# A change to a kernel

A Trainium2 kernel in raw Bass. Each change is traced through the code before it is run; then its result is given, and at the end why.

## The inputs

From the reference program:

~~~python
kernel_name = 'mk_macaron_d1_jaxref_r2_87d737'
~~~

The reference program's inputs, by name, type and shape:

~~~text
L0_attn_x: float32 [2, 4096, 512]
L0_attn_Wq: float32 [512, 512]
L0_attn_Wk: float32 [512, 512]
L0_attn_Wv: float32 [512, 512]
L0_attn_Wo: float32 [512, 512]
L0_attn_bo: float32 [512]
L0_ffn_attn_mask: bool [2048, 2048]
L0_ffn_Wg: float32 [512, 16]
L0_ffn_Wq: float32 [16, 512, 64]
L0_ffn_bq: float32 [16, 64]
L0_ffn_Wkv: float32 [16, 512, 128]
L0_ffn_bkv: float32 [16, 128]
L0_ffn_Wo: float32 [16, 64, 512]
L0_ffn_bo: float32 [512]
L0_ffn_ln_g: float32 [512]
L0_ffn_ln_b: float32 [512]
~~~

## The kernel

This version passes the check below. Parts that the changes do not touch are left out, as marked.

~~~python
from contextlib import ExitStack
import concourse.bass as bass
from concourse import mybir
P = 128
BATCH, LEN, E = 2, 4096, 512
H, D = 16, 32
QUADS = P // D
GROUPS = E // P
C = 128
CHUNKS = LEN // C
DA = D + 1
TOK = BATCH * C
EPS = 1e-5
# ... lines 14 to 25 left out
HI, LO = 0, 1
# ... lines 27 to 33 left out
class Signal:
    def __init__(self, sem, per, by=1, base=0):
        self.sem, self.per, self.by, self.base = sem, per, by, base
    def upto(self, i, k=0):
        return self.sem, self.at(i, k)
    def at(self, i, k=0):
        return i * (self.per * self.by) + (self.base + self.by * (k + 1))
def build(nc, x, Wq, Wk, Wv, Wo, attn_bo, ln_g, ln_b, out):
    with ExitStack() as ctx:
# ... lines 43 to 48 left out
        def sig(name, per, by=1, base=0):
            return Signal(sem(name), per, by, base)
# ... lines 51 to 56 left out
        neg_half = sb("neg_half", [P, BATCH])
# ... lines 58 to 78 left out
        stat2 = sb("stat2", [P, BATCH, 2])
        var0 = sb("var0", [P, BATCH])
        var1 = sb("var1", [P, BATCH])
        var2 = sb("var2", [P, BATCH])
        rstd0 = sb("rstd0", [P, BATCH])
        rstd1 = sb("rstd1", [P, BATCH])
        rstd2 = sb("rstd2", [P, BATCH])
# ... lines 86 to 95 left out
        AM = sb("AM", [P, 4, E])
        A = sb("A", [P, BATCH, 2, GROUPS, E], F16)
# ... lines 98 to 109 left out
        Y = sb("Y", [P, BATCH, E])
# ... lines 111 to 140 left out
        stat2_raw, stat2_done = sig("stat2_raw", 2), sig("stat2_done", 2)
        var0_done, var1_done, var2_done = sig("var0_done", 1), sig("var1_done", 1), sig("var2_done", 1)
        neg_mean_done, offset1_done = sig("neg_mean_done", 1), sig("offset1_done", 1)
        rstd0_done, rstd1_done, rstd2_done = sig("rstd0_done", 1), sig("rstd1_done", 1), sig("rstd2_done", 1)
        x1bo_done = sig("x1bo_done", 1)
        g0_done, g2_done = sig("g0_done", 2), sig("g2_done", 2)
# ... lines 147 to 150 left out
        k_filled, k_exp, k_relu = sig("k_filled", 2), sig("k_exp", 2), sig("k_relu", 2)
        k_phi, k_hi, k_lo, k_spread = sig("k_phi", 2), sig("k_hi", 2), sig("k_lo", 2), sig("k_spread", 2)
        v_filled, v_hi, v_lo = sig("v_filled", 2), sig("v_hi", 2), sig("v_lo", 2)
        x_turned = [sig(f"x_turned{b}", 1, 16) for b in range(BATCH)]
        q_turned = [sig(f"q_turned{b}", 1, 16) for b in range(BATCH)]
        k_turned = [sig(f"k_turned{b}", 1, 16) for b in range(BATCH)]
        attn_turned = [sig(f"attn_turned{b}", 1, 16) for b in range(BATCH)]
# ... lines 158 to 163 stand in the diff
        s_added, s_hi, s_lo = sig("s_added", 2), sig("s_hi", 2), sig("s_lo", 2)
        attn_hi, attn_lo = sig("attn_hi", 2), sig("attn_lo", 2)
        out_filled, x2_done = sig("out_filled", 2), sig("x2_done", 2)
        x2_gained, y_done = sig("x2_gained", 2), sig("y_done", 2)
        y_stored = sig("y_stored", 1, 16)
        steps = CHUNKS
# ... lines 170 to 175 left out
        class Step:
# ... lines 177 to 179 left out
            def chunk(self, ahead):
                return self.t * 2 + (self.r + ahead)
# ... lines 182 to 185 left out
            def has(self, ahead):
                return not self.number or 0 <= self.chunk(ahead) < steps
            def before(self):
                if self.number and self.chunk(0) == -1:
                    return Step(0, steps + 2)
                return Step(self.t, self.r - 1)
        def run(eng, body):
            for s in range(1, 4):
                body(Step(0, s))
# ... lines 195 to 201 stand in the diff
        passed = {e: sem(f"passed_{e}") for e in ("sp", "pool", "dve", "act")}
        def stand(eng, name):
            eng.sem_inc(passed[name], 1)
        block = ctx.enter_context(nc.Block())
        @block.sync
        def _(sp):
            def load_x(i):
                sp.dma_start(X[:, i], x[:, i * C:(i + 1) * C, :].rearrange("b p e -> p b e")).then_inc(x_loaded[i], 16)
            load_x(0)
            sp.dma_start(gain[:], ln_g.rearrange("(a n) -> a n", a=1).to_broadcast([P, E])).then_inc(gain_loaded, 16)
            sp.dma_start(shift[:], ln_b.rearrange("(a n) -> a n", a=1).to_broadcast([P, E])).then_inc(shift_loaded, 16)
            for m in W_ORDER:
                sp.dma_start(wnat[m], weights[m].rearrange("(c p) e -> p c e", p=P)).then_inc(w_loaded[m], 16)
            sp.dma_start(obias[:], attn_bo.rearrange("(a n) -> a n", a=1).to_broadcast([P, E])).then_inc(obias_loaded, 16)
            load_x(1)
            def ops(st):
                s, n, f, back = st.chunk(0), st.chunk(1), st.chunk(2), st.chunk(-1)
                PROJECT, ATTEND, FRONT, FINISH = st.has(1), st.has(0), st.has(2), st.has(-1)
                class Ops:
                    def turn_x(b):
                        if not FRONT:
                            return
                        if PROJECT:
                            sp.wait_ge(*v_filled.upto(n, b))
                            stand(sp, "sp")
                        sp.wait_ge(*x_lo.upto(f, b))
# ... lines 228 to 230 left out
                    def turn_k(b):
                        if not PROJECT:
                            return
                        if FINISH:
                            sp.wait_ge(*sc_filled.upto(back, 4 * b + 3))
                            stand(sp, "sp")
                        sp.wait_ge(*k_lo.upto(n, b))
# ... lines 238 to 242 left out
                    def turn_q(b):
# ... lines 244 to 252 left out
                        sp.wait_ge(*q_spread.upto(n, b))
# ... lines 254 to 256 left out
                    def turn_attn(b):
                        if not ATTEND:
                            return
                        if FINISH:
                            sp.wait_ge(*out_filled.upto(back, b))
                            stand(sp, "sp")
                        sp.wait_ge(*attn_lo.upto(s, b))
# ... lines 264 to 277 left out
            def opening():
                early, first, second = ops(Step(0, -2)), ops(Step(0, -1)), ops(Step(0, 0))
                early.turn_x(0)
                early.turn_x(1)
                first.turn_q(0)
                first.turn_k(0)
                first.turn_x(0)
                first.turn_q(1)
                first.turn_x(1)
                first.turn_k(1)
# ... lines 288 to 294 stand in the diff
            count = [0]
            def link(ins):
                count[0] += 1
                ins.then_inc(pool_step, 1)
                pool.wait_ge(pool_step, count[0])
            g.memset(neg_half[:], -0.5)
# ... lines 301 to 311 left out
            def ops(st):
                s, n, f, back = st.chunk(0), st.chunk(1), st.chunk(2), st.chunk(-1)
                PROJECT, ATTEND, FRONT, FINISH = st.has(1), st.has(0), st.has(2), st.has(-1)
                class Ops:
                    def x1_bias():
# ... lines 317 to 321 left out
                        if FINISH:
                            pool.wait_ge(*x2_done.upto(back, 1))
                        g.tensor_tensor(X1BO[:, st.parity(1)], X1[:],
                                        obias[:].unsqueeze(1).to_broadcast([P, BATCH, E]), ALU.add).then_inc(x1bo_done.sem, 1)
                    def rstd0_of_x():
# ... lines 327 to 332 left out
                        g.tensor_scalar(var0[:], stat0[:, :, 1], 1.0 + EPS, EPS * EPS, ALU.mult, ALU.add).then_inc(var0_done.sem, 1)
                        pool.wait_ge(*var0_done.upto(f))
                        g.tensor_tensor(rstd0[:], var0[:], neg_half[:], ALU.pow).then_inc(rstd0_done.sem, 1)
                    def rstd1_of_x1():
# ... lines 337 to 343 left out
                        g.tensor_scalar(var1[:], stat1[:, :, 1], 1.0, EPS, ALU.mult, ALU.add).then_inc(var1_done.sem, 1)
                        g.tensor_tensor(neg_mean[:], stat1[:, :, 0], minus_one[:], ALU.mult).then_inc(neg_mean_done.sem, 1)
                        pool.wait_ge(*var1_done.upto(f))
                        g.tensor_tensor(rstd1[:], var1[:], neg_half[:], ALU.pow).then_inc(rstd1_done.sem, 1)
                        pool.wait_ge(*neg_mean_done.upto(f))
                        pool.wait_ge(*rstd1_done.upto(f))
                        g.tensor_tensor(offset1[:], neg_mean[:], rstd1[:], ALU.mult).then_inc(offset1_done.sem, 1)
                    def rstd2_of_x2():
                        if not FINISH:
                            return
                        if st.has(-2):
                            pool.wait_ge(*g2_done.upto(st.chunk(-2), 1))
                        pool.wait_ge(*stat2_done.upto(back, 1))
                        stand(pool, "pool")
# ... lines 358 to 365 stand in the diff
                        stand(pool, "pool")
                        am = AM[:, k % 4].rearrange("p (h q) -> p h q", h=QUADS)
                        g.affine_select(out=am, in_=am, compare_op=ALU.is_ge, fill=0.0, base=0,
                                        pattern=[[0, QUADS], [1, C]], channel_multiplier=-1).then_inc(sc_cut.sem, 1)
                    def split_a(b, hg):
# ... lines 371 to 376 stand in the diff
                        if not PROJECT:
                            return
                        pool.wait_ge(*k_hi.upto(n, b))
                        stand(pool, "pool")
                        hi = KN[st.parity(1)][:, b]
                        g.tensor_copy(hi[:, :, K_HI + 1:SLOTS], hi[:, :, K_HI].unsqueeze(2).to_broadcast([P, H, 2, D])).then_inc(k_spread.sem, 1)
                    def spread_q(b):
                        if not PROJECT:
                            return
                        pool.wait_ge(*q_hi.upto(n, b))
                        stand(pool, "pool")
                        g.tensor_copy(QN[:, b, :, Q_LAST], QN[:, b, :, Q_HI]).then_inc(q_spread.sem, 1)
                    def split_s(b):
                        if not (ATTEND and PROJECT):
                            return
                        pool.wait_ge(*s_hi.upto(s, b))
                        pool.wait_ge(*av_filled.upto(s, 2 * b + 1))
                        stand(pool, "pool")
                        g.tensor_tensor(SS[:, b], S[:, b], SC_HI[:, b], ALU.subtract).then_inc(s_lo.sem, 1)
# ... lines 396 to 420 left out
            def opening():
# ... lines 422 to 434 left out
                second.cut(0, 1)
                second.split_a(0, 1)
                second.split_a(0, 2)
                second.cut(0, 3)
                second.split_a(0, 3)
                second.spread_k(0)
                second.cut(1, 1)
# ... lines 442 to 447 stand in the diff
            def square(j, c):
                m = W_ORDER[j]
                act.wait_ge(w_loaded[m], 16)
                if j or c:
                    act.wait_ge(w_summed, j * GROUPS + c)
                a.activation(wsq, wnat[m][:, c], ACT.Square, accum_out=sumsq[:, m, c:c + 1]).then_inc(w_summed, 1)
            def w_half(j, c):
# ... lines 455 to 457 left out
                a.activation(wT[m][:, HI, c], W_BANKS[k][:], ACT.Copy, scale=w_scale[:, m:m + 1]).then_inc(wT_hi, 1)
            def ops(st):
                s, n, f, back = st.chunk(0), st.chunk(1), st.chunk(2), st.chunk(-1)
                PROJECT, ATTEND, FRONT, FINISH = st.has(1), st.has(0), st.has(2), st.has(-1)
                class Ops:
                    def next_x():
# ... lines 464 to 467 left out
                        start = st.chunk(4) * C
                        a.dma_start(X[:, st.parity(4)], x[:, bass.ds(start, C), :].rearrange("b p e -> p b e")).then_inc(x_loaded[st.parity(4)], 16)
                    def store_y():
                        if not FINISH:
                            return
# ... lines 473 to 478 stand in the diff
                        act.wait_ge(*rstd0_done.upto(f))
                        if not PROJECT:
                            act.wait_ge(gain_scaled, 1)
                        else:
                            act.wait_ge(*x_lo.upto(n, b))
                        a.activation(TP[b][:], gain[:], ACT.Identity, bias=1.0, scale=rstd0[:, b:b + 1]).then_inc(g0_done.sem, 1)
# ... lines 485 to 491 stand in the diff
                            act.wait_ge(*x_lo.upto(n, b))
                        else:
                            act.wait_ge(*attn_lo.upto(back, b))
                        a.activation(TP[b][:], gain[:], ACT.Identity, bias=1.0, scale=rstd2[:, b:b + 1]).then_inc(g2_done.sem, 1)
                    def normalise(b):
                        if not FRONT:
                            return
                        act.wait_ge(*offset1_done.upto(f))
                        if ATTEND:
                            act.wait_ge(*attn_lo.upto(s, b))
                        a.activation(TP[b][:], X1[:, b], ACT.Identity, bias=offset1[:, b:b + 1],
                                     scale=rstd1[:, b:b + 1]).then_inc(xn_done.sem, 1)
                    def x_half(b):
                        if not FRONT:
                            return
                        act.wait_ge(*xn_done.upto(f, b))
                        if PROJECT:
                            act.wait_ge(*x_turned[b].upto(n))
                        a.activation(XH[:, b, HI], TP[b][:], ACT.Copy, scale=X_UP).then_inc(x_hi.sem, 1)
                    def exp_relu_k(b):
# ... lines 512 to 520 left out
                    def exp_relu_q(b):
# ... lines 522 to 530 left out
                    def q_half(b):
                        if not PROJECT:
                            return
                        act.wait_ge(*q_phi.upto(n, b))
                        if ATTEND:
                            act.wait_ge(*q_turned[b].upto(s))
                        a.activation(QN[:, b, :, Q_HI:Q_LO], PJ[b].rearrange("p (h d) -> p h d", d=D).unsqueeze(2).to_broadcast([P, H, Q_LO - Q_HI, D]),
                                     ACT.Copy, scale=f_scale[:, 0:1]).then_inc(q_hi.sem, 1)
                    def k_half(b):
                        if not PROJECT:
                            return
                        act.wait_ge(*k_phi.upto(n, b))
                        if FINISH:
                            act.wait_ge(*st_filled.upto(back, 2 * b + 1))
# ... lines 545 to 551 stand in the diff
                        if k >= 4:
                            act.wait_ge(*a_lo.upto(s, k - 4))
                        elif FINISH:
                            act.wait_ge(*a_lo.upto(back, k + 4))
                        a.activation(AM[:, k % 4], SC[hg % 2][:], ACT.Copy, scale=SUM_DOWN).then_inc(sc_copied.sem, 1)
                    def split_a(b, hg):
# ... lines 558 to 564 stand in the diff
                    def v_half(b):
                        if not PROJECT:
                            return
                        act.wait_ge(*v_filled.upto(n, b))
                        if FINISH:
                            act.wait_ge(*av_filled.upto(back, 2 * b + 1))
                            act.wait_ge(*st_filled.upto(back, 2 * b + 1))
                        a.activation(VN[st.parity(1)][:, b, HI, :, 0:D], PJ[b].rearrange("p (h d) -> p h d", h=H),
                                     ACT.Copy, scale=V_SCALE).then_inc(v_hi.sem, 1)
                    def sums(b):
                        if not ATTEND:
                            return
                        act.wait_ge(*av_filled.upto(s, 2 * b + 1))
                        if FINISH:
                            act.wait_ge(*rden_done.upto(back, b))
                        av = AV2[:, :, 0:2 * QUADS * DA].rearrange("p f (h d) -> p f h d", d=DA)
                        a.activation(DEN[:, b], av[:, :, :, D], ACT.Identity, bias=den_eps[:, 0:1]).then_inc(den_done.sem, 1)
                    def attn_half(b):
                        if not ATTEND:
                            return
                        act.wait_ge(*attn_done.upto(s, b))
                        if FINISH:
                            act.wait_ge(*attn_turned[b].upto(back))
                        a.activation(ATTN[:, b, HI], TP[b][:], ACT.Copy, scale=ATTN_UP).then_inc(attn_hi.sem, 1)
                    def s_half(b):
                        if not (ATTEND and PROJECT):
                            return
                        act.wait_ge(*s_added.upto(s, b))
                        if FINISH:
                            act.wait_ge(*s_lo.upto(back, b))
                        a.activation(SC_HI[:, b], S[:, b], ACT.Copy, scale=low_rows[:, 0:1]).then_inc(s_hi.sem, 1)
# ... lines 596 to 636 left out
            def opening():
# ... lines 638 to 701 left out
                second.copy_scores(0, 3)
                second.exp_relu_k(1)
                second.k_half(0)
                second.next_x()
                second.split_a(0, 3)
                second.copy_scores(1, 1)
                second.split_a(1, 0)
# ... lines 709 to 714 stand in the diff
            count = [0]
            def link(ins):
                count[0] += 1
                ins.then_inc(dve_setup, 1)
# ... lines 719 to 726 left out
            def half_gain():
                dve.wait_ge(gain_loaded, 16)
                v.tensor_scalar(gain[:], gain[:], 0.5, None, ALU.mult).then_inc(gain_scaled, 1)
            def half_shift():
                dve.wait_ge(shift_loaded, 16)
                v.tensor_scalar(shift[:], shift[:], 0.5, None, ALU.mult).then_inc(shift_scaled, 1)
            def row_sums(j):
                m = W_ORDER[j]
                dve.wait_ge(w_summed, (j + 1) * GROUPS)
# ... lines 736 to 740 left out
            def scale_w(j):
                m = W_ORDER[j]
                at = slice(m, m + 1)
# ... lines 744 to 747 left out
                v.tensor_scalar(w_scale[:, at], rpow2[:, at], TOP / HALF_EXP, None, ALU.mult).then_inc(w_scaled, 1)
                dve.wait_ge(w_scaled, j + 1)
            def scale_rest(j):
                m = W_ORDER[j]
                at = slice(m, m + 1)
# ... lines 753 to 772 left out
            def ops(st):
                s, n, f, back = st.chunk(0), st.chunk(1), st.chunk(2), st.chunk(-1)
                PROJECT, ATTEND, FRONT, FINISH = st.has(1), st.has(0), st.has(2), st.has(-1)
                class Ops:
# ... lines 777 to 793 left out
                    def front_gain(b):
# ... lines 795 to 798 left out
                        v.scalar_tensor_tensor(TP[b][:], X[:, st.parity(2), b], stat0[:, b, 0:1], TP[b][:],
                                               ALU.subtract, ALU.mult).then_inc(x_gained.sem, 1)
                    def front_x1(b):
# ... lines 802 to 809 left out
                        v.scalar_tensor_tensor(X1[:, b], TP[b][:], stat0[:, b, 0:1], shift[:],
                                               ALU.add, ALU.add).then_inc(x1_done.sem, 1)
# ... lines 812 to 818 left out
                    def front_mean1(b):
# ... lines 820 to 827 left out
                    def x_low(b):
                        if not FRONT:
                            return
                        dve.wait_ge(*x_hi.upto(f, b))
                        v.scalar_tensor_tensor(XH[:, b, LO], TP[b][:], X_UP, XH[:, b, HI],
                                               ALU.mult, ALU.subtract).then_inc(x_lo.sem, 1)
                    def mask(b, hg):
                        if not ATTEND:
# ... lines 836 to 849 stand in the diff
                        dve.wait_ge(*q_relu.upto(n, b))
                        v.scalar_tensor_tensor(PJ[b], PHI[:, 2 + b], 1.0, PJ[b],
                                               ALU.min, ALU.add).then_inc(q_phi.sem, 1)
                    def low_q(b):
                        if not PROJECT:
                            return
                        dve.wait_ge(*q_hi.upto(n, b))
                        v.scalar_tensor_tensor(QN[:, b, :, Q_LO], PJ[b].rearrange("p (h d) -> p h d", d=D), f_scale[:, 0:1],
                                               QN[:, b, :, Q_HI], ALU.mult, ALU.subtract).then_inc(q_lo.sem, 1)
                    def phi_k(b):
                        if not PROJECT:
                            return
                        dve.wait_ge(*k_relu.upto(n, b))
                        v.scalar_tensor_tensor(PHI[:, b], PHI[:, b], 1.0, PJ[b],
                                               ALU.min, ALU.add).then_inc(k_phi.sem, 1)
                    def low_k(b):
                        if not PROJECT:
                            return
                        dve.wait_ge(*k_hi.upto(n, b))
                        v.scalar_tensor_tensor(KN[st.parity(1)][:, b, :, K_LO], PHI[:, b].rearrange("p (h d) -> p h d", d=D), f_scale[:, 1:2],
                                               KN[st.parity(1)][:, b, :, K_HI], ALU.mult, ALU.subtract).then_inc(k_lo.sem, 1)
                    def low_v(b):
                        if not PROJECT:
                            return
                        dve.wait_ge(*v_hi.upto(n, b))
                        v.scalar_tensor_tensor(VN[st.parity(1)][:, b, LO, :, 0:D], PJ[b].rearrange("p (h d) -> p h d", h=H),
                                               V_SCALE, VN[st.parity(1)][:, b, HI, :, 0:D],
                                               ALU.mult, ALU.subtract).then_inc(v_lo.sem, 1)
                    def reciprocals(b):
                        if not ATTEND:
                            return
                        dve.wait_ge(*den_done.upto(s, b))
                        if FINISH:
                            dve.wait_ge(*attn_done.upto(back, b))
                        v.reciprocal(RDEN[:, b], DEN[:, b]).then_inc(rden_done.sem, 1)
                    def quotient(b):
# ... lines 886 to 896 left out
                    def add_s(b):
# ... lines 898 to 905 left out
                    def attn_low(b):
                        if not ATTEND:
                            return
                        dve.wait_ge(*attn_hi.upto(s, b))
                        v.scalar_tensor_tensor(ATTN[:, b, LO], TP[b][:], ATTN_UP, ATTN[:, b, HI],
                                               ALU.mult, ALU.subtract).then_inc(attn_lo.sem, 1)
                    def add_out(b):
# ... lines 913 to 921 left out
                    def out_stats(b):
                        if not ATTEND:
                            return
                        dve.wait_ge(*x2_done.upto(s, b))
                        if FINISH:
                            dve.wait_ge(*stat2_done.upto(back, b))
                        v.bn_stats(raw2[:, b], X2[:, b]).then_inc(stat2_raw.sem, 1)
                    def out_mean(b):
# ... lines 930 to 937 left out
                    def back_gain(b):
                        if not FINISH:
                            return
                        dve.wait_ge(*stat2_done.upto(back, b))
                        dve.wait_ge(*g2_done.upto(back, b))
                        v.scalar_tensor_tensor(TP[b][:], X2[:, b], stat2[:, b, 0:1], TP[b][:],
                                               ALU.subtract, ALU.mult).then_inc(x2_gained.sem, 1)
                    def back_y(b):
                        if not FINISH:
                            return
                        dve.wait_ge(*x2_gained.upto(back, b))
                        if b == 0 and st.has(-2):
                            dve.wait_ge(*y_stored.upto(st.chunk(-2)))
                        v.scalar_tensor_tensor(Y[:, b], TP[b][:], stat2[:, b, 0:1], shift[:],
                                               ALU.add, ALU.add).then_inc(y_done.sem, 1)
# ... lines 953 to 1001 left out
            def opening():
# ... lines 1003 to 1084 left out
                second.mask(0, 2)
                second.phi_k(1)
                second.low_k(0)
                second.mask(1, 0)
                second.front_stats1(0)
                second.front_stats1(1)
                second.mask(1, 2)
# ... lines 1092 to 1097 stand in the diff
            pe.wait_ge(consts_done, 1)
            def w_turn(j, c):
                m, k = W_ORDER[j], j * GROUPS + c
                pe.wait_ge(w_loaded[m], 16)
                if k >= W_REUSE:
                    pe.wait_ge(wT_lo, k - len(spare) + 1)
                for o in range(GROUPS):
# ... lines 1105 to 1114 left out
            def ops(st):
                s, n, f, back = st.chunk(0), st.chunk(1), st.chunk(2), st.chunk(-1)
                PROJECT, ATTEND, FRONT, FINISH = st.has(1), st.has(0), st.has(2), st.has(-1)
# ... lines 1118 to 1124 left out
                class Ops:
                    def project_q(b):
                        if not PROJECT:
                            return
                        if not ATTEND:
                            pe.wait_ge(wT_lo, 2 * GROUPS)
                        pe.wait_ge(*k_phi.upto(n, b))
                        project(0, b, q_filled)
                    def project_k(b):
                        if not PROJECT:
                            return
                        if not ATTEND:
                            pe.wait_ge(wT_lo, GROUPS)
                        pe.wait_ge(*x_turned[b].upto(n))
                        if FINISH:
                            pe.wait_ge(*x2_done.upto(back, b))
# ... lines 1141 to 1143 left out
                    def project_v(b):
                        if not PROJECT:
                            return
                        if not ATTEND:
                            pe.wait_ge(wT_lo, 3 * GROUPS)
                        pe.wait_ge(*q_lo.upto(n, b))
                        project(2, b, v_filled)
                    def scores(b, hg):
                        if not ATTEND:
                            return
                        k = b * GROUPS + hg
                        if hg == 0:
                            if not FINISH:
                                pe.wait_ge(wT_lo, 4 * GROUPS)
# ... lines 1158 to 1165 stand in the diff
                            head = hg * QUADS + h
                            ins = t_.matmul(SC[hg % 2][:, h * C:(h + 1) * C], KS[cur][0:STACK, head, b * C:(b + 1) * C],
                                            QS[cur][0:STACK, head, b * C:(b + 1) * C], start=True, stop=True)
                        ins.then_inc(sc_filled.sem, 1)
# ... lines 1170 to 1176 stand in the diff
                            pe.wait_ge(*s_added.upto(s, 0))
                        elif b == 1:
                            pe.wait_ge(*attn_done.upto(s, 0))
                        elif FINISH:
                            pe.wait_ge(*s_added.upto(back, 1))
                        for j in range(H // 2):
                            head = hf * (H // 2) + j
                            hg, h = divmod(head, QUADS)
# ... lines 1185 to 1191 left out
                    def update(b, hf):
# ... lines 1193 to 1202 left out
                    def project_out(b):
# ... lines 1204 to 1208 left out
                        else:
                            pe.wait_ge(*x2_done.upto(back, b))
# ... lines 1211 to 1242 left out
            def opening():
# ... lines 1244 to 1277 left out
                second.scores(0, 2)
                second.scores(0, 3)
                second.project_k(1)
                second.scores(1, 0)
                second.scores(1, 1)
                second.attend(0, 0)
                second.project_q(0)
# ... lines 1285 to 1290 stand in the diff
    import numpy as _np
    import concourse.bacc as _bacc
    from concourse import mybir as _mybir
    from concourse.bass_utils import run_bass_kernel_spmd as _run
    nc = _bacc.Bacc("TRN2", target_bir_lowering=False, num_devices=1)
# ... lines 1296 to 1307 left out
~~~

## The check

Each version is built for the chip and then run in the instruction-level simulator with its race detector on. The run must end, and the outputs must be finite and agree with the reference within bounds. A version can fail by a data race, a semaphore race, a deadlock, NaN or inf, wrong values, a read of memory that it has not written, or a refusal by the build. The simulator fills memory that was never written with NaN and refuses most reads of bytes that still belong to an earlier tile.

## Change 1, to the kernel above

~~~diff
--- before.py
+++ after.py
@@ -158,6 +158,7 @@
         sc_filled, sc_masked = sig("sc_filled", 8), sig("sc_masked", 4)
         sc_copied, sc_cut = sig("sc_copied", 4), sig("sc_cut", 4)
         a_hi, a_lo = sig("a_hi", 8), sig("a_lo", 8)
+        a_lo_last = sig("a_lo_last", 4)
         av_filled, den_done, rden_done, attn_done = (sig("av_filled", 4), sig("den_done", 2),
                                                      sig("rden_done", 2), sig("attn_done", 2))
         st_filled = sig("st_filled", 4)
@@ -195,7 +196,7 @@
             with eng.Fori(2, steps // 2 - 2) as t:
                 body(Step(t, 0))
                 body(Step(t, 1))
-            for s in range(steps - 4, steps + 2):
+            for s in range(steps - 4, steps - 2):
                 body(Step(0, s))
         def pair_wait(eng, sems, st, ahead, by):
             eng.wait_ge(sems[st.parity(ahead)], st.pair(ahead, by))
@@ -288,7 +289,25 @@
                 second.turn_k(0)
             opening()
             run(sp, body)
-            sp.wait_ge(y_stored.sem, y_stored.at(steps - 1))
+            def closing():
+                fourth, third, second = ops(Step(0, steps - 3)), ops(Step(0, steps - 2)), ops(Step(0, steps - 1))
+                fourth.turn_q(0)
+                fourth.turn_attn(0)
+                fourth.turn_q(1)
+                fourth.turn_attn(1)
+                fourth.turn_x(0)
+                fourth.turn_x(1)
+                fourth.turn_k(1)
+                third.turn_k(0)
+                third.turn_q(0)
+                third.turn_attn(0)
+                third.turn_q(1)
+                third.turn_attn(1)
+                third.turn_k(1)
+                second.turn_attn(0)
+                second.turn_attn(1)
+            closing()
+            sp.wait_ge(y_stored.sem, y_stored.at(steps - 1, 1))
         @block.gpsimd
         def _(pool):
             g = nc.gpsimd
@@ -358,8 +377,15 @@
                         g.tensor_scalar(var2[:], stat2[:, :, 1], 1.0 + EPS, EPS * EPS, ALU.mult, ALU.add).then_inc(var2_done.sem, 1)
                         pool.wait_ge(*var2_done.upto(back))
                         g.tensor_tensor(rstd2[:], var2[:], neg_half[:], ALU.pow).then_inc(rstd2_done.sem, 1)
+                    def rstd2_of_tile(b):
+                        if b == 0 and st.has(-2):
+                            pool.wait_ge(*g2_done.upto(st.chunk(-2), 1))
+                        pool.wait_ge(*stat2_done.upto(back, b))
+                        g.tensor_scalar(var2[:, b:b + 1], stat2[:, b, 1:2], 1.0 + EPS, EPS * EPS, ALU.mult, ALU.add).then_inc(var2_done.sem, 1)
+                        pool.wait_ge(*var2_done.upto(back, b))
+                        g.tensor_tensor(rstd2[:, b:b + 1], var2[:, b:b + 1], neg_half[:, b:b + 1], ALU.pow).then_inc(rstd2_done.sem, 1)
                     def cut(b, hg):
-                        if not ATTEND:
+                        if not (ATTEND and PROJECT):
                             return
                         k = b * GROUPS + hg
                         pool.wait_ge(*sc_copied.upto(s, k // 2))
@@ -371,6 +397,8 @@
                         if not ATTEND:
                             return
                         k = b * GROUPS + hg
+                        if not PROJECT and hg % 2:
+                            return
                         pool.wait_ge(*a_hi.upto(s, k))
                         g.tensor_tensor(A[:, b, LO, hg], AM[:, k % 4], A[:, b, HI, hg], ALU.subtract).then_inc(a_lo.sem, 1)
                     def spread_k(b):
@@ -442,6 +470,46 @@
                 second.split_a(1, 0)
             opening()
             run(pool, body)
+            def closing():
+                fourth, third, second, last = ops(Step(0, steps - 3)), ops(Step(0, steps - 2)), ops(Step(0, steps - 1)), ops(Step(0, steps))
+                fourth.cut(1, 3)
+                fourth.spread_q(0)
+                fourth.split_a(1, 1)
+                fourth.split_a(1, 2)
+                fourth.split_a(1, 3)
+                fourth.spread_q(1)
+                fourth.rstd1_of_x1()
+                third.cut(0, 1)
+                fourth.spread_k(1)
+                third.split_a(0, 0)
+                third.split_a(0, 1)
+                third.split_a(0, 2)
+                third.x1_bias()
+                third.cut(0, 3)
+                third.rstd2_of_x2()
+                fourth.split_s(0)
+                third.split_a(0, 3)
+                third.cut(1, 1)
+                third.split_a(1, 0)
+                third.spread_k(0)
+                fourth.split_s(1)
+                third.cut(1, 3)
+                third.spread_q(0)
+                third.split_a(1, 1)
+                third.split_a(1, 2)
+                third.split_a(1, 3)
+                third.spread_q(1)
+                third.spread_k(1)
+                second.split_a(0, 0)
+                second.split_a(0, 2)
+                second.rstd2_of_x2()
+                third.split_s(0)
+                second.split_a(1, 0)
+                third.split_s(1)
+                second.split_a(1, 2)
+                last.rstd2_of_tile(0)
+                last.rstd2_of_tile(1)
+            closing()
         @block.scalar
         def _(act):
             a = nc.scalar
@@ -473,6 +541,9 @@
                         act.wait_ge(*y_done.upto(back, 1))
                         stand(act, "act")
                         a.dma_start(out[:, bass.ds(back * C, C), :].rearrange("b p e -> p b e"), Y[:]).then_inc(y_stored.sem, 16)
+                    def store_tile(b):
+                        act.wait_ge(*y_done.upto(back, b))
+                        a.dma_start(out[b, bass.ds(back * C, C), :], Y[:, b]).then_inc(y_stored.sem, 16)
                     def front_scale(b):
                         if not FRONT:
                             return
@@ -485,7 +556,7 @@
                     def back_scale(b):
                         if not FINISH:
                             return
-                        act.wait_ge(*rstd2_done.upto(back))
+                        act.wait_ge(*rstd2_done.upto(back, 0 if ATTEND else b))
                         if FRONT:
                             act.wait_ge(*x1_done.upto(f, b))
                         elif PROJECT:
@@ -545,7 +616,7 @@
                         a.activation(KN[st.parity(1)][:, b, :, K_HI], PHI[:, b].rearrange("p (h d) -> p h d", d=D),
                                      ACT.Copy, scale=f_scale[:, 1:2]).then_inc(k_hi.sem, 1)
                     def copy_scores(b, hg):
-                        if not ATTEND:
+                        if not (ATTEND and PROJECT):
                             return
                         k = b * GROUPS + hg
                         act.wait_ge(*sc_filled.upto(s, k))
@@ -558,7 +629,10 @@
                         if not ATTEND:
                             return
                         k = b * GROUPS + hg
-                        act.wait_ge(*(sc_cut if hg % 2 else sc_masked).upto(s, k // 2))
+                        if PROJECT:
+                            act.wait_ge(*(sc_cut if hg % 2 else sc_masked).upto(s, k // 2))
+                        else:
+                            act.wait_ge(*sc_masked.upto(s, k))
                         if hg == 0 and FINISH:
                             act.wait_ge(*av_filled.upto(back, 2 * b + 1))
                         a.activation(A[:, b, HI, hg], AM[:, k % 4], ACT.Copy).then_inc(a_hi.sem, 1)
@@ -709,6 +783,81 @@
                 second.exp_relu_q(0)
             opening()
             run(act, body)
+            def closing():
+                fourth, third, second, last = ops(Step(0, steps - 3)), ops(Step(0, steps - 2)), ops(Step(0, steps - 1)), ops(Step(0, steps))
+                fourth.copy_scores(1, 3)
+                fourth.back_scale(1)
+                fourth.sums(0)
+                fourth.q_half(0)
+                fourth.split_a(1, 1)
+                fourth.split_a(1, 2)
+                fourth.exp_relu_q(1)
+                fourth.split_a(1, 3)
+                fourth.attn_half(0)
+                fourth.q_half(1)
+                fourth.sums(1)
+                fourth.v_half(0)
+                fourth.normalise(0)
+                fourth.attn_half(1)
+                fourth.k_half(1)
+                fourth.x_half(0)
+                fourth.v_half(1)
+                third.copy_scores(0, 1)
+                fourth.normalise(1)
+                fourth.x_half(1)
+                third.copy_scores(0, 3)
+                third.split_a(0, 0)
+                fourth.store_y()
+                third.split_a(0, 1)
+                third.split_a(0, 2)
+                fourth.s_half(0)
+                fourth.s_half(1)
+                third.exp_relu_k(0)
+                third.split_a(0, 3)
+                third.k_half(0)
+                third.back_scale(0)
+                third.copy_scores(1, 1)
+                third.exp_relu_k(1)
+                third.split_a(1, 0)
+                third.exp_relu_q(0)
+                third.copy_scores(1, 3)
+                third.back_scale(1)
+                third.sums(0)
+                third.q_half(0)
+                third.split_a(1, 1)
+                third.split_a(1, 2)
+                third.exp_relu_q(1)
+                third.split_a(1, 3)
+                third.attn_half(0)
+                third.q_half(1)
+                third.sums(1)
+                third.v_half(0)
+                third.attn_half(1)
+                third.k_half(1)
+                third.v_half(1)
+                second.split_a(0, 0)
+                third.store_y()
+                second.split_a(0, 1)
+                second.split_a(0, 2)
+                third.s_half(0)
+                third.s_half(1)
+                second.split_a(0, 3)
+                second.back_scale(0)
+                second.split_a(1, 0)
+                second.back_scale(1)
+                second.sums(0)
+                second.split_a(1, 1)
+                second.split_a(1, 2)
+                second.split_a(1, 3)
+                second.attn_half(0)
+                second.sums(1)
+                second.attn_half(1)
+                second.store_y()
+                last.back_scale(0)
+                last.back_scale(1)
+                last.store_tile(0)
+                last.store_tile(1)
+            closing()
         @block.vector
         def _(dve):
             v = nc.vector
@@ -836,14 +985,22 @@
                             return
                         k = b * GROUPS + hg
                         dve.wait_ge(*sc_filled.upto(s, k))
-                        if k >= 4:
+                        if k >= 4 and PROJECT:
                             dve.wait_ge(*a_lo.upto(s, k - 4))
+                        elif k >= 4:
+                            dve.wait_ge(*(a_lo_last.upto(0, hg // 2) if hg % 2 else a_lo.upto(s, hg // 2)))
                         elif FINISH:
                             dve.wait_ge(*a_lo.upto(back, k + 4))
                         v.tensor_tensor(AM[:, k % 4].rearrange("p (h q) -> p h q", h=QUADS),
                                         SC[hg % 2][:].rearrange("p (h q) -> p h q", h=QUADS),
                                         causal[:].unsqueeze(1).to_broadcast([P, QUADS, C]),
                                         ALU.mult).then_inc(sc_masked.sem, 1)
+                    def split_a(b, hg):
+                        if not ATTEND or PROJECT or hg % 2 == 0:
+                            return
+                        k = b * GROUPS + hg
+                        dve.wait_ge(*a_hi.upto(s, k))
+                        v.tensor_tensor(A[:, b, LO, hg], AM[:, k % 4], A[:, b, HI, hg], ALU.subtract).then_inc(a_lo_last.sem, 1)
                     def phi_q(b):
                         if not PROJECT:
                             return
@@ -1092,6 +1249,100 @@
                 second.phi_q(0)
             opening()
             run(dve, body)
+            def closing():
+                fourth, third, second, last = ops(Step(0, steps - 3)), ops(Step(0, steps - 2)), ops(Step(0, steps - 1)), ops(Step(0, steps))
+                fourth.back_y(0)
+                fourth.reciprocals(0)
+                fourth.quotient(0)
+                fourth.front_mean1(0)
+                fourth.low_q(0)
+                fourth.front_mean1(1)
+                fourth.phi_q(1)
+                fourth.add_s(0)
+                fourth.attn_low(0)
+                fourth.back_gain(1)
+                fourth.low_q(1)
+                fourth.back_y(1)
+                fourth.reciprocals(1)
+                fourth.quotient(1)
+                fourth.low_v(0)
+                fourth.attn_low(1)
+                fourth.low_k(1)
+                third.mask(0, 0)
+                fourth.x_low(0)
+                fourth.low_v(1)
+                third.mask(0, 2)
+                fourth.x_low(1)
+                fourth.add_s(1)
+                fourth.add_out(0)
+                fourth.add_out(1)
+                fourth.out_stats(0)
+                fourth.out_stats(1)
+                fourth.out_mean(0)
+                fourth.out_mean(1)
+                third.phi_k(0)
+                third.mask(1, 0)
+                third.back_gain(0)
+                third.low_k(0)
+                third.mask(1, 2)
+                third.phi_k(1)
+                third.phi_q(0)
+                third.back_y(0)
+                third.reciprocals(0)
+                third.quotient(0)
+                third.low_q(0)
+                third.phi_q(1)
+                third.add_s(0)
+                third.attn_low(0)
+                third.back_gain(1)
+                third.low_q(1)
+                third.back_y(1)
+                third.reciprocals(1)
+                third.quotient(1)
+                third.low_v(0)
+                third.attn_low(1)
+                third.low_k(1)
+                second.mask(0, 0)
+                second.mask(0, 1)
+                third.low_v(1)
+                second.mask(0, 2)
+                second.mask(0, 3)
+                third.add_s(1)
+                third.add_out(0)
+                third.add_out(1)
+                third.out_stats(0)
+                third.out_stats(1)
+                third.out_mean(0)
+                third.out_mean(1)
+                second.split_a(0, 1)
+                second.split_a(0, 3)
+                second.mask(1, 0)
+                second.mask(1, 1)
+                second.back_gain(0)
+                second.mask(1, 2)
+                second.mask(1, 3)
+                second.split_a(1, 1)
+                second.split_a(1, 3)
+                second.back_y(0)
+                second.reciprocals(0)
+                second.quotient(0)
+                second.attn_low(0)
+                second.back_gain(1)
+                second.back_y(1)
+                second.reciprocals(1)
+                second.quotient(1)
+                second.attn_low(1)
+                second.add_out(0)
+                second.add_out(1)
+                second.out_stats(0)
+                second.out_stats(1)
+                second.out_mean(0)
+                second.out_mean(1)
+                last.back_gain(0)
+                last.back_y(0)
+                last.back_gain(1)
+                last.back_y(1)
+            closing()
         @block.tensor
         def _(pe):
             t_ = nc.tensor
@@ -1158,8 +1409,10 @@
                             pe.wait_ge(*k_turned[b].upto(s))
                             pe.wait_ge(*q_turned[b].upto(s))
                         reader = sc_copied if hg % 2 else sc_masked
-                        if k >= 2:
+                        if k >= 2 and PROJECT:
                             pe.wait_ge(*reader.upto(s, k // 2 - 1))
+                        elif k >= 2:
+                            pe.wait_ge(*sc_masked.upto(s, k - 2))
                         elif FINISH:
                             pe.wait_ge(*reader.upto(back, 3))
                         for h in range(QUADS):
@@ -1170,7 +1423,11 @@
                     def attend(b, hf):
                         if not ATTEND:
                             return
-                        pe.wait_ge(*a_lo.upto(s, b * GROUPS + 2 * hf + 1))
+                        if PROJECT:
+                            pe.wait_ge(*a_lo.upto(s, b * GROUPS + 2 * hf + 1))
+                        else:
+                            pe.wait_ge(*a_lo.upto(s, 2 * b + hf))
+                            pe.wait_ge(*a_lo_last.upto(0, 2 * b + hf))
                         if FINISH and hf == 0:
                             pe.wait_ge(*s_lo.upto(back, b))
                         if b == 1 and PROJECT:
@@ -1285,6 +1542,60 @@
                 second.scores(1, 2)
             opening()
             run(pe, body)
+            def closing():
+                fourth, third, second = ops(Step(0, steps - 3)), ops(Step(0, steps - 2)), ops(Step(0, steps - 1))
+                fourth.scores(1, 3)
+                fourth.attend(0, 1)
+                fourth.project_q(1)
+                fourth.update(0, 0)
+                fourth.update(0, 1)
+                fourth.project_v(0)
+                fourth.attend(1, 0)
+                fourth.attend(1, 1)
+                fourth.project_v(1)
+                third.scores(0, 0)
+                third.scores(0, 1)
+                fourth.project_out(0)
+                third.scores(0, 2)
+                third.scores(0, 3)
+                fourth.update(1, 0)
+                fourth.update(1, 1)
+                fourth.project_out(1)
+                third.project_k(0)
+                third.project_k(1)
+                third.scores(1, 0)
+                third.scores(1, 1)
+                third.project_q(0)
+                third.scores(1, 2)
+                third.attend(0, 0)
+                third.scores(1, 3)
+                third.attend(0, 1)
+                third.project_q(1)
+                third.update(0, 0)
+                third.update(0, 1)
+                third.project_v(0)
+                third.attend(1, 0)
+                third.attend(1, 1)
+                third.project_v(1)
+                second.scores(0, 0)
+                second.scores(0, 1)
+                third.project_out(0)
+                second.scores(0, 2)
+                second.scores(0, 3)
+                third.update(1, 0)
+                third.update(1, 1)
+                third.project_out(1)
+                second.scores(1, 0)
+                second.scores(1, 1)
+                second.scores(1, 2)
+                second.attend(0, 0)
+                second.scores(1, 3)
+                second.attend(0, 1)
+                second.attend(1, 0)
+                second.attend(1, 1)
+                second.project_out(0)
+                second.project_out(1)
+            closing()
 _INS = ['L0_attn_x', 'L0_attn_Wq', 'L0_attn_Wk', 'L0_attn_Wv', 'L0_attn_Wo', 'L0_attn_bo', 'L0_ffn_ln_g', 'L0_ffn_ln_b']
 _OUTS = [((BATCH, LEN, E), 'float32')]
 def kernel(**inputs):
~~~

### Trace

1. The diff, in order.
 - New semaphore `a_lo_last`. `run` stops at `steps - 2`.
 - SP gets `closing()`, and its final wait becomes `y_stored.at(steps - 1, 1)`.
 - Pool: `rstd2_of_tile(b)` on `var2`/`rstd2` columns, `cut` only with PROJECT, odd `split_a` dropped in the last chunk, and `closing()`.
 - ACT: `store_tile`, `back_scale` index, `copy_scores` only with PROJECT, `split_a` wait, and `closing()`.
 - DVE: `mask` waits, new odd `split_a` writing `A[:, b, LO, hg]`, and `closing()`.
 - PE: `scores` and `attend` waits, and `closing()`.

2. Stages. `steps` = 32. `fourth` is 29 (front 31, project 30, finish 28), `third` is 30 (project 31, no FRONT, finish 29), `second` is 31 (attend 31, finish 30, no PROJECT), and `last` is 32 (finish 31 only). The prologue ends on PE with `second.scores(1, 2)` of step 0. If the omitted body ends in the same place, the closing's first PE call, `fourth.scores(1, 3)`, is its continuation. Pool, ACT and DVE line up the same way: `fourth.cut(1, 3)`, `fourth.copy_scores(1, 3)` and `fourth.back_y(0)`. The body itself is left out.

3. Does the final store wait have a reachable value? `at(31, 1)` = 31·16 + 16·2 = 528. `store_y` runs for chunks 0 to 30, giving 496, and two `store_tile` calls add 32, making 528. The DMA page of the Trainium skill warns that two DMAs sharing one semaphore can satisfy an intermediate threshold early. Here the only wait after the two tile stores asks for the full total. The earlier wait in `last.back_y(0)`, `y_stored.upto(30)` = 496, comes before `y_done(31, 0)`, hence before either tile store is issued. `last.back_y(1)` follows that wait on DVE, and writes `Y[:, 1]` while the first tile store reads `Y[:, 0]`, which is disjoint.

4. Per-tile rstd. `var2_done.upto(31, b)` is 32 for b=0 and 33 for b=1. Thirty-one increments come from chunks 0 to 30, then one per tile. `rstd2_done.upto(back, 0 if ATTEND else b)` gives 32 and 33 in `last`, and 31 in `second`. Overwriting `rstd2` is held by `g2_done.upto(30, 1)`, after which both ACT reads and the earlier pow have finished. The tile 1 write touches column 1 while ACT may read column 0. `stat2[:, b, 1:2]`, `var2[:, b:b + 1]` and `neg_half[:, b:b + 1]` are [P, 1] SBUF views, so GpSimd touches no PSUM.

5. Last-chunk scores banks. `sc_masked` has 31·4 = 124 before chunk 31, and eight masks bring 132. ACT `split_a` waits 124 + k + 1. PE for k >= 2 waits `sc_masked.upto(31, k - 2)`, the mask that read the same `SC[hg % 2]`. For k=0 it waits `sc_masked(30, 3)` and for k=1 `sc_copied(30, 3)`, the old readers of those banks. DVE issues the masks in k order, 0 to 7, so each count names its mask.

6. AM slots. Masks k=0..3 wait `a_lo.upto(30, k + 4)`; chunk 30 still has PROJECT, so Pool makes all eight increments. Chunk 31: Pool increments `a_lo` for k=0,2,4,6, giving 249 to 252, and DVE increments `a_lo_last` for k=1,3,5,7, giving 1 to 4. `mask(1, 0)` waits 249 (k=0, slot 0), `mask(1, 2)` 250 (k=2), `mask(1, 1)` `a_lo_last` 1 (k=1), and `mask(1, 3)` 2 (k=3). Each names the last reader of its slot, and that reader waited `a_hi`, so ACT's read is also over.

7. `attend` in chunk 31: (0,0) waits 249 and 1, covering hg 0 and 1; (0,1) 250 and 2; (1,0) 251 and 3; (1,1) 252 and 4. The halves match. The DVE write of `A[:, b, LO, hg]` follows `a_hi`, and ACT waited `av_filled.upto(30, 2b + 1)` at hg=0, so PE has finished with the older A.

8. Could the new DVE order lock? DVE reaches `second.split_a(0, 1)` after `third.out_mean(1)`, which needs `third.project_out(1)` on PE. Before that, PE runs `second.scores(0, 3)`, needing only `mask(0, 1)`, which is earlier on DVE. ACT reaches `second.split_a(0, 1)` after `third.store_y` (y_done of 29). `third.s_half(1)` needs `add_s(1)`, which DVE issues after `mask(0, 3)`; PE has already filled that score and runs `third.update(1, 1)` next. No return edge appears.

9. Next stretch. `mask(1, 0)` needs `scores(1, 0)` and Pool's `split_a(0, 0)`. `back_gain(0)` needs `back_scale(0)` on ACT, which needs Pool's `second.rstd2_of_x2`; that sits after Pool's `split_a(0, 2)` and needs `third.out_mean`, both earlier. `mask(1, 3)` needs `scores(1, 3)`, behind `attend(0, 0)`, which needs `s_lo(30, 0)` from Pool's `third.split_s(0)`, ahead of `split_a(1, 0)`. `split_a(1, 1)` on DVE needs ACT past `sums(0)`, hence `attend(0, 1)`; that needs 250 and 2, both already issued, and `scores(1, 3)`, which waits only `mask(1, 1)`. The chain advances.

10. Tail. `attend(1, 0)` waits `attn_done(31, 0)`, from `quotient(0)`, which follows `sums(0)` and `reciprocals(0)`. ACT `attn_half(0)` precedes `sums(1)`, which needs `attend(1, 1)`. `project_out` needs `attn_turned`, from `second.turn_attn`, fed by `attn_low`. `last.back_scale(b)` needs `rstd2_done` and `attn_lo(31, b)`, so TP[b] is free; Pool waits `stat2_done(31, b)`, produced earlier on DVE. No cycle.

11. Earlier seam. `third.x1_bias` waits `x2_done(29, 1)`, which needs `fourth.project_out(1)`, which needs `third.scores(0, 3)` and thus `third.copy_scores(0, 1)`; that waits `a_lo(29, 5)`, from Pool's earlier `fourth.split_a(1, 1)`. `third.project_k` needs `x_turned(31)`, sent by `fourth.turn_x`. `third.turn_k(1)` on SP comes before the chunk 31 scores need it. `back_scale` in `third` takes `x_lo(31, b)`, and in `second` takes `attn_lo(30, b)`.

12. Operands. DVE's `split_a` takes two SBUF inputs both starting at partition 0 and writes F16, as Pool's did. `store_tile` writes `out[b, ds(31·128, 128), :]`, rows 3968 to 4095, from a [128, 512] tile, which is in bounds. The semaphore total cannot be formed; one is added.

13. Weighing. No fault is found. The riskiest new access is DVE's reuse of AM slots shared between Pool and DVE splits; it is closed by `dve.wait_ge(*(a_lo_last.upto(0, hg // 2) if hg % 2 else a_lo.upto(s, hg // 2)))`. The remaining doubt is the match between the omitted loop body and the start of each `closing()`. The forecast is a pass.

Verdict before the run: it passes the check (chance of passing: 88 in 100).

### Result

The version passed the check.

## Why change 1 passed

A near version deadlocked:

~~~text
DeadlockException: Deadlock detected!
simulate(): machine quiescent with 14 timeline(s) still parked — deadlock:
  Core 0: DVE waits for ACT, ACT waits for DVE.
  The program has branches, so an instruction said to be still to come may never run.
  Core 0: DVE is stuck at I-4207 (TensorTensor, kernel.py:1003): a_hi (Sem176) is 251 and must be >= 252. ACT I-2736 (Activation, kernel.py:638) would add 1, but comes 2 instructions after I-2733, where ACT is stuck; 4 more instructions would add to it.
[cut]
~~~

From that version to this one:

~~~diff
--- before.py
+++ after.py
@@ -1308,6 +1308,4 @@
                 second.mask(0, 2)
                 second.mask(0, 3)
-                second.split_a(0, 1)
-                second.split_a(0, 3)
                 third.add_s(1)
                 third.add_out(0)
@@ -1317,4 +1315,6 @@
                 third.out_mean(0)
                 third.out_mean(1)
+                second.split_a(0, 1)
+                second.split_a(0, 3)
                 second.mask(1, 0)
                 second.mask(1, 1)
~~~

The easiest place to break is DVE's new odd `split_a` in chunk 31, because it waits on ACT while ACT still owes work that needs DVE. ACT's `closing()` issues `second.split_a(0, 2)`, `third.s_half(0)`, `third.s_half(1)`, then `second.split_a(0, 3)`. `s_half(1)` waits `s_added.upto(s, 1)`, 30·2 + 2 = 62, which `third.add_s(1)` on DVE supplies. In the passing order `third.add_s(1)` comes before `second.split_a(0, 3)`, so ACT can move on and raise `a_hi`.

The near version put both DVE splits ahead of `third.add_s(1)`. DVE's `dve.wait_ge(*a_hi.upto(s, k))` with k=3 asks for 31·8 + 4 = 252. The message shows `a_hi` at 251, with the ACT Activation that would add 1 two instructions beyond I-2733. DVE therefore held back `add_s(1)`, and ACT could not reach the increment. The message does not name the wait at I-2733; it is likely the `s_added` wait, since it reports that ACT waits for DVE. `second.split_a(0, 1)` got through, as its 250 was reached.

The rule comes from the code: each engine's program order and its waits must form no cycle.

The trace in hindsight. The forecast was right. Step 8 decided it: it placed DVE's splits after `third.out_mean(1)` and named the edge from `third.s_half(1)` to `add_s(1)`. It did not spell out the cycle that the opposite order makes, and step 13 ranked AM slot reuse higher.

One statement is false. Step 8 says PE "runs third.update(1, 1) next"; after `second.scores(0, 3)` comes `third.update(1, 0)`, then `third.update(1, 1)`. The closure does not depend on it.

Step 2's seam rested on the left-out loop body, and steps 8 to 10 on the left-out bodies of `add_s`, `out_mean` and `quotient`. The pass settles both doubts for the simulator; no chip run is shown.

To carry over. When part of a chain of splits moves to another engine, list for each new wait what the producing engine must finish before that increment, and check that none of it is issued later on the waiting engine.
